# Graph attention layers followed by a capacity-limited top-1 expert network

A Trainium2 kernel in raw Bass, and a series of changes to it. Each change is traced through the code, then its result is given.

The kernel runs as a series of phases, each with its own semaphores, which `Phase.__exit__` clears and frees before an all-engine barrier. In `score`, gpsimd gathers rows of `T["xl"]` into the 16-slot ring `xg`, the tensor engine adds the matching `xr` rows in PSUM, and the scalar queue spills each pair of slots to `T["edges_xl"]`. In `combine`, the vector engine builds one-hot tiles `put` and weighted rows `scaled`, the tensor engine sums them per destination, and running totals go to `T["sums"]`. In `route`, tokens are ranked per expert and scattered into zeroed `T["tokens"]`; `feed_forward` then writes `T["answers"]`, and `gather` reads it back through `T["take"]`. Explicit semaphore counts order the engines and DMAs inside a phase.

## The inputs

The reference program's inputs, by name, type and shape:

~~~text
x: float32 [6250, 256]
src: int32 [100000]
dst: int32 [100000]
L0_gnn_Wl1: float32 [256, 256]
L0_gnn_Wr1: float32 [256, 256]
L0_gnn_att1: float32 [4, 64]
L0_gnn_b1: float32 [256]
L0_gnn_Wl2: float32 [256, 256]
L0_gnn_Wr2: float32 [256, 256]
L0_gnn_att2: float32 [1, 256]
L0_gnn_b2: float32 [256]
L0_ffn_gate_w: float32 [256, 8]
L0_ffn_gate_b: float32 [8]
L0_ffn_w1: float32 [8, 256, 1024]
L0_ffn_b1: float32 [8, 1024]
L0_ffn_w2: float32 [8, 1024, 256]
L0_ffn_b2: float32 [8, 256]
~~~

## The kernel

This version passes the check below. Parts that the changes do not touch are left out, as marked.

~~~python
from contextlib import ExitStack
import concourse.bass as bass
from concourse import mybir
ALU = mybir.AluOpType
ACT = mybir.ActivationFunctionType
F32 = mybir.dt.float32
I32 = mybir.dt.int32
U32 = mybir.dt.uint32
BF16 = mybir.dt.bfloat16
AX = mybir.AxisListType
P = 128
N, D, E = 6250, 256, 100000
H1 = 4
NB = -(-N // P)
LAST = N - P * (NB - 1)
NPAD = NB * P
W = D + H1
EROWS = -(-E // P) + 2
ROWS = -(-E // P)
NG = 440
assert (ROWS + NB - 1 + NB) // 2 <= NG
NS = 2 * NG
Q = 110
J = NS // Q
TL = J * P
GQ = J // 2
assert Q * J == NS
BIG = 1.0e30
EPS = 1e-5
NX, F = 8, 1024
CAP = -(-5 * N // (4 * NX))
SLOTS = 1024
ZROW = NX * SLOTS - 1
ECH = 125
assert E % ECH == 0
AUXW = 9
AW = D + AUXW
RING = 16
DUMP = 4
class Mark:
    def __init__(self, sem):
        self.sem, self.n = sem, 0
    def __call__(self, ins):
        ins.then_inc(self.sem, 1)
        self.n += 1
        return self.n
def bcast_mid(ap, n):
    return ap.unsqueeze(1).broadcast_to([ap.shape[0], n, ap.shape[1]])
def bcast_last(ap, n):
    return ap.unsqueeze(len(ap.shape)).broadcast_to([*ap.shape, n])
class Phase:
    def __init__(self, nc, name):
        self.nc, self.name, self.sems, self.stack = nc, name, [], ExitStack()
    def __enter__(self):
        return self
    def __exit__(self, *_):
        self.stack.close()
        self.nc.clear_and_free_semaphores(self.sems)
        self.nc.all_engine_barrier()
    def sem(self, name):
        self.sems.append(self.nc.alloc_semaphore(f"{self.name}_{name}"))
        return self.sems[-1]
    def sb(self, name, shape, dt=F32):
        return self.stack.enter_context(self.nc.sbuf_tensor(f"{self.name}_{name}", shape, dt))
def build(nc, x, src, dst, gnn, ffn, out):
    with ExitStack() as ctx:
        def sb(name, shape, dt=F32, stack=ctx):
            return stack.enter_context(nc.sbuf_tensor(name, shape, dt))
        def dram(name, shape, dt=F32):
            return nc.dram_tensor(name, shape, dt, kind="Internal").ap()
        T = {}
# ... lines 72 to 81 left out
        T["sums"] = dram("sums", (NPAD + DUMP * P, AW))
        T["tokens"] = dram("tokens", (NX * SLOTS, W))
        T["answers"] = dram("answers", (NX * SLOTS, D))
        T["psum"] = ctx.enter_context(nc.psum_tensor("psum", [P, 8, 512], F32))
        T["x"] = sb("x_res", [P, NB, D])
# ... lines 87 to 118 left out
def blocks(eng, body):
    with eng.Fori(0, NB // 2) as n:
        for k in range(2):
            body(2 * n + k, k, n)
    body(NB - 1, 0, NB // 2)
def make_tables(nc, ph, T, x, src, dst):
# ... lines 125 to 176 left out
    with nc.Block() as block:
        V_BELOW, V_ROWS, V_TABS, V_KEYS, V_TURN = [0], [0], [0], [0], [0, 0]
# ... lines 179 to 181 left out
            def after(n):
                dve.wait_ge(dve_done, n)
            def link(ins):
                after(done(ins))
# ... lines 186 to 357 left out
def heads_of(ap, heads):
    return ap.rearrange("p (h c) -> p h c", h=heads)
def at_block(t, i):
    return t[:, bass.ds(i, 1), :].rearrange("p o f -> p (o f)")
def nodes(nc, ph, T, gnn, phase):
# ... lines 363 to 405 left out
    with nc.Block() as block:
        @block.vector
        def _(dve):
            done = Mark(chain)
            def link(ins):
                dve.wait_ge(chain, done(ins))
# ... lines 412 to 419 left out
            if merging:
                dve.sem_inc(v_ready, 2)
                dve.wait_ge(self_in, 16)
                me, mm, d1, d2, den, _, _, t = (sm[:, n] for n in range(8))
# ... lines 424 to 447 left out
            def normalised(i, k, n):
                dve.wait_ge(h_turned, i + 1)
                dve.tensor_scalar(h[:, k, :], at_block(T["x"], i), mean_var[:, bass.ds(i, 1), 0],
                                  rstd[:, 1, bass.ds(i, 1)], ALU.subtract, ALU.mult).then_inc(h_ready, 1)
# ... lines 452 to 482 left out
            def body(i, k, n):
                merged(i, k, n) if merging else normalised(i, k, n)
                if projecting:
                    own_logits(i, k, n)
            blocks(dve, body)
        @block.scalar
        def _(act):
# ... lines 490 to 492 left out
            if merging:
                act.sem_inc(elu_steps, 6)
                act.wait_ge(exp_ready, 2)
                for d in (2, 3):
# ... lines 497 to 515 left out
        def _(pe):
# ... lines 517 to 531 left out
            if projecting:
                pe.sem_inc(h_turned, 2)
                pe.wait_ge(w_ready, 4)
                blocks(pe, body)
        @block.gpsimd
        def _(pool):
            if projecting:
                pool.sem_inc(m_done, 2)
                pool.sem_inc(self_done, 2)
            if merging:
                pool.wait_ge(weights_in, 16 * n_weights)
# ... lines 543 to 549 left out
                    pool.wait_ge(b_steps, i + 1)
                    pool.tensor_tensor(vb[:, k, :], vb[:, k, :], bias_row[:], ALU.add).then_inc(b_done, 1)
                if projecting:
                    pool.wait_ge(xl_copied, i + 1)
                    pool.wait_ge(xr_copied, i + 1)
                    pool.wait_ge(self_done, i + 1)
                    pool.tensor_tensor(m_self[:, k, :], proj[:, k, 0, :], proj[:, k, 1, :], ALU.add
                                       ).then_inc(m_done, 1)
                    pool.wait_ge(m_done, i + 3)
                    pool.wait_ge(red_done, i + 1)
                    pool.tensor_tensor(at_block(T["self_logits"], i)[:, 0:heads], red[:, k, 0:heads],
                                       m_self[:, k, D:D + heads], ALU.add).then_inc(self_done, 1)
            blocks(pool, body)
        @block.sync
        def _(sp):
            if projecting:
                for side, m in enumerate((w_l, w_r)):
                    for a in range(2):
                        sp.dma_start(w[:, a, side, 0:D], m[a * P:(a + 1) * P, :]).then_inc(weights_in, 16)
                sp.dma_start(att_row[:], att.rearrange("h c -> (h c)").partition_broadcast(P)).then_inc(weights_in, 16)
            if merging:
                sp.dma_start(bias_row[:], bias.partition_broadcast(P)).then_inc(weights_in, 16)
                sp.dma_start(aux[:], T["sums"][0:NPAD, D:AW].rearrange("(b p) a -> p b a", p=P)).then_inc(self_in, 16)
            def load(i, k):
                if merging:
                    sp.wait_ge(v_ready, i + 1)
                    sp.dma_start(sums[:, k, :], T["sums"][bass.ds(i * P, P), 0:D]).then_inc(sums_in[k], 16)
                    sp.dma_start(own[:, k, :], T["xl"][bass.ds(i * P, P), 0:D]).then_inc(own_in[k], 16)
            def store(i, k):
                if projecting:
                    sp.wait_ge(xl_copied, i + 1)
                    sp.dma_start(T["xl"][bass.ds(i * P, P), :], proj[:, k, 0, :]).then_inc(out_l[k], 16)
                    sp.wait_ge(xr_copied, i + 1)
                    sp.dma_start(T["xr"][bass.ds(i * P, P), :], proj[:, k, 1, :]).then_inc(out_r[k], 16)
            load(0, 0)
            with sp.Fori(0, NB // 2) as n:
                load(2 * n + 1, 1)
                store(2 * n, 0)
                load(2 * n + 2, 0)
                store(2 * n + 1, 1)
            store(NB - 1, 0)
            if projecting:
                for k in range(2):
                    uses = NB // 2 + (k == 0)
                    sp.wait_ge(out_l[k], 16 * uses)
                    sp.wait_ge(out_r[k], 16 * uses)
def score(nc, ph, T, weights, layer):
    sb, sem = ph.sb, ph.sem
    psum = T["psum"]
    heads = H1 if layer == 0 else 1
    ITER = NS // RING
    HALF = RING // 2
    G = RING // 2
    XR = 4
    BANKS = 8
    xg = sb("xg", [P, RING, W])
    xr = sb("xr", [P, XR, W])
    index = sb("index", [P, 2, HALF], I32)
    rel_row = sb("rel_row", [P, 2, HALF * P], BF16)
    pick = sb("pick", [P, 2, HALF * P])
    relu = sb("relu", [P, 2, 2, D])
    red = sb("red", [P, 2, 2, H1])
    att_row = sb("att_row", [P, D])
    att_relu = sb("att_relu", [P, D])
    landed = [sem(f"landed{k}") for k in range(RING)]
    spilled = [sem(f"spilled{k}") for k in range(G)]
    xr_in = [sem(f"xr_in{k}") for k in range(XR)]
    rel_in = [sem(f"rel_in{k}") for k in range(2)]
    att_in, att_done, index_done = sem("att_in"), sem("att_done"), sem("index_done")
    asked = sem("asked")
    picked, mm_done, ps_free = sem("picked"), sem("mm_done"), sem("ps_free")
    relu_done, red_done = sem("relu_done"), sem("red_done")
    with nc.Block() as block:
        @block.gpsimd
        def _(pool):
            with pool.Fori(0, ITER) as i:
                for k in range(RING):
                    if k % HALF == 0:
                        pool.wait_ge(index_done, 2 * i + k // HALF + 1)
                    pool.wait_ge(mm_done, RING * i + k + 1)
                    pool.wait_ge(spilled[k // 2], 16 * i)
                    pool.sem_inc(asked, 1)
                    pool.indirect_dma_start(
                        out=xg[:, k, :], out_offset=None, in_=T["xl"],
                        in_offset=bass.IndirectOffsetOnAxis(ap=index[:, k // HALF, k % HALF:k % HALF + 1], axis=0),
                        bounds_check=NPAD - 1, oob_is_err=False).then_inc(landed[k], 16)
        @block.scalar
        def _(act):
            def indices(half, first):
                act.copy(index[:, half, :], T["src_lane"][:, bass.ds(first, HALF)]).then_inc(index_done, 1)
            indices(0, 0)
            indices(1, HALF)
            with act.Fori(0, ITER) as i:
                for g in range(G):
                    act.wait_ge(landed[2 * g], 16 * (i + 1))
                    act.wait_ge(landed[2 * g + 1], 16 * (i + 1))
                    act.dma_start(T["edges_xl"][bass.ds(G * i + g, 1)].rearrange("o p f -> p (o f)"),
                                  xg[:, 2 * g:2 * g + 2, :].rearrange("p t f -> p (t f)")).then_inc(spilled[g], 16)
                    if g % (G // 2) == G // 2 - 1:
                        half = g // (G // 2)
                        indices(half, RING * i + RING + HALF * half)
            for g in range(G):
                act.wait_ge(spilled[g], 16 * ITER)
        @block.sync
        def _(sp):
            sp.dma_start(att_row[:], weights[2].rearrange("h c -> (h c)").partition_broadcast(P)).then_inc(att_in, 16)
            sp.sem_inc(picked, 2)
            def rel_rows(half_id, half):
                sp.wait_ge(picked, half_id + 1)
                sp.dma_start(rel_row[:, half, :], T["rel"][bass.ds(HALF * P * half_id, HALF * P)].partition_broadcast(P)
                             ).then_inc(rel_in[half], 16)
            rel_rows(0, 0)
            with sp.Fori(0, ITER) as i:
                for g in range(G):
                    if g == 0:
                        rel_rows(2 * i + 1, 1)
                    if g == G // 2:
                        rel_rows(2 * i + 2, 0)
                    row = sp.value_load(T["block_row_s"][0:1, bass.ds(G * i + g, 1)], min_val=0, max_val=NPAD - P)
                    sp.wait_ge(mm_done, RING * i + 2 * g + RING + 2 - 2 * XR)
                    sp.dma_start(xr[:, g % XR, :], T["xr"][bass.ds(row, P), :]).then_inc(xr_in[g % XR], 16)
        @block.tensor
        def _(pe):
            pe.sem_inc(mm_done, RING)
            with pe.Fori(0, ITER) as i:
                for k in range(RING):
                    g = k // 2
                    bank = k % BANKS
                    if k % HALF == 0:
                        pe.wait_ge(picked, 2 * i + k // HALF + 3)
                    if k % 2 == 0:
                        pe.wait_ge(xr_in[g % XR], 16 * (G // XR * i + g // XR + 1))
                        pe.wait_ge(ps_free, G * i + g + 1)
                    pe.wait_ge(landed[k], 16 * (i + 1))
                    pe.matmul(psum[:, bank, 0:W], T["ident"][:], xg[:, k, :], start=True, stop=False)
                    pe.matmul(psum[:, bank, 0:W], pick[:, k // HALF, (k % HALF) * P:(k % HALF + 1) * P],
                              xr[:, g % XR, :], start=False, stop=True).then_inc(mm_done, 1)
        @block.vector
        def _(dve):
            dve.sem_inc(ps_free, BANKS // 2)
            dve.wait_ge(att_in, 16)
            dve.tensor_scalar(att_relu[:], att_row[:], 0.8, None, ALU.mult).then_inc(att_done, 1)
            dve.wait_ge(att_done, 1)
            def make_pick(i, half):
                dve.wait_ge(rel_in[half], 16 * (i + 1))
                dve.wait_ge(mm_done, RING * i + HALF * (half + 1))
                dve.tensor_scalar(pick[:, half, :], rel_row[:, half, :], T["part"][:], None, ALU.is_equal
                                  ).then_inc(picked, 1)
            make_pick(0, 0)
            with dve.Fori(0, ITER) as i:
                for g in range(G):
# ... lines 701 to 735 left out
            def link(ins):
                dve.wait_ge(chain, done(ins))
# ... lines 738 to 778 left out
            def back_to(n, what):
                h, half = n // 2, n % 2
                to = T["aux"][:, :, what * H1 + h].rearrange("p (q j) -> p j q", j=J)[:, 4 * half:4 * half + 4, :]
                return to, psum[:, n, :].rearrange("p (j l) -> p j l", j=4)[:, :, 0:Q]
# ... lines 783 to 787 left out
        def _(act):
            for h in range(heads):
                act.wait_ge(diff_ready, h + 1)
                act.activation(lg[:, h, :], lg[:, h, :], ACT.Exp).then_inc(exp_done, 1)
            for n in range(n_turn):
                h, half = n // 2, n % 2
                act.wait_ge(back, 2 + n + 1)
                to = T["aux"][:, :, h].rearrange("p (q j) -> p j q", j=J)[:, 4 * half:4 * half + 4, :]
                act.copy(to, psum[:, n, :].rearrange("p (j l) -> p j l", j=4)[:, :, 0:Q]).then_inc(back_copied, 1)
# ... lines 797 to 820 left out
                        jj = 4 * half + j
                        ins = pe.transpose(psum[:, n, j * P:j * P + Q], frm[:, h, jj * P:(jj + 1) * P],
                                           T["ident"][0:Q, 0:Q])
                    ins.then_inc(back, 1)
def combine(nc, ph, T, layer):
    sb, sem = ph.sb, ph.sem
    psum = T["psum"]
    heads = H1 if layer == 0 else 1
    G = 4
    ITER = NG // G
    rows = sb("rows", [P, G, 2 * W])
    scaled = sb("scaled", [P, G, 2, D])
    put = sb("put", [P, G, 2, P])
    total = sb("total", [P, G, AW])
    rows_in = [sem(f"rows_in{k}") for k in range(G)]
    stored = [sem(f"stored{k}") for k in range(G)]
    put_done, scaled_done, summed, total_done, zeroed = (
        sem("put_done"), sem("scaled_done"), sem("summed"), sem("total_done"), sem("zeroed"))
    with nc.Block() as block:
        @block.sync
        def _(sp):
            with sp.Fori(0, ITER) as i:
                for g in range(G):
                    sp.wait_ge(scaled_done, G * i + g + 1)
                    sp.dma_start(rows[:, g, :], T["edges_xl"][bass.ds(G * i + g, 1)].rearrange("o p f -> p (o f)")
                                 ).then_inc(rows_in[g], 16)
        @block.vector
        def _(dve):
            for g in range(G):
                dve.memset(total[:, g, :], 0.0).then_inc(zeroed, 1)
            dve.wait_ge(zeroed, G)
            dve.sem_inc(total_done, 2 * G)
            dve.sem_inc(scaled_done, G)
            def scale(i, g):
                group = G * i + g
                dve.wait_ge(summed, group + 1)
                for t in range(2):
                    dve.tensor_scalar(put[:, g, t, :], T["lane"][:, 0, :], T["rel_lane"][:, bass.ds(2 * group + t, 1)],
                                      None, ALU.is_equal).then_inc(put_done, 1)
                dve.wait_ge(rows_in[g], 16 * (i + 1))
                dve.tensor_tensor(
                    scaled[:, g].rearrange("p t (h c) -> p t h c", h=heads),
                    rows[:, g, :].rearrange("p (t w) -> p t w", t=2)[:, :, 0:D].rearrange(
                        "p t (h c) -> p t h c", h=heads),
                    bcast_last(T["aux"][:, bass.ds(2 * group, 2), 0:heads], D // heads), ALU.mult
                ).then_inc(scaled_done, 1)
            def add(i, g):
                group = G * i + g
                keep = T["keep_s"][:, bass.ds(group, 1)]
                dve.wait_ge(summed, group + G + 1)
                dve.wait_ge(stored[g], 16 * i)
                dve.wait_ge(total_done, 2 * group + 2 * G)
                old = total[:, (g - 1) % G]
                dve.scalar_tensor_tensor(total[:, g, 0:D], old[:, 0:D], keep, psum[:, g, 0:D], ALU.mult, ALU.add
                                         ).then_inc(total_done, 1)
                dve.scalar_tensor_tensor(total[:, g, D:], old[:, D:], keep, psum[:, G + g, 0:AUXW], ALU.mult, ALU.add
                                         ).then_inc(total_done, 1)
            with dve.Fori(0, ITER) as i:
                scale(i, 0)
                for g in range(1, G):
                    scale(i, g)
                    add(i, g - 1)
                add(i, G - 1)
        @block.tensor
        def _(pe):
            pe.sem_inc(summed, G)
            with pe.Fori(0, ITER) as i:
                for g in range(G):
                    group = G * i + g
                    pe.wait_ge(put_done, 2 * group + 2)
                    pe.wait_ge(scaled_done, group + G + 1)
                    pe.wait_ge(total_done, 2 * group + 2)
                    for t in range(2):
                        pe.matmul(psum[:, g, 0:D], put[:, g, t, :], scaled[:, g, t, :], start=t == 0, stop=t == 1)
                    for t in range(2):
                        ins = pe.matmul(psum[:, G + g, 0:AUXW], put[:, g, t, :],
                                        T["aux"][:, bass.ds(2 * group + t, 1), :].rearrange("p o a -> p (o a)"),
                                        start=t == 0, stop=t == 1)
                    ins.then_inc(summed, 1)
        @block.scalar
        def _(act):
            with act.Fori(0, ITER) as i:
                for g in range(G):
                    row = act.value_load(T["sum_row_s"][0:1, bass.ds(G * i + g, 1)], min_val=0,
                                         max_val=NPAD + (DUMP - 1) * P)
                    act.wait_ge(total_done, 2 * (G * i + g) + 2 + 2 * G)
                    act.dma_start(T["sums"][bass.ds(row, P), :], total[:, g, :]).then_inc(stored[g], 16)
            for g in range(G):
                act.wait_ge(stored[g], 16 * ITER)
def experts(nc, T, ffn, out):
    with ExitStack() as stack:
        T["give"] = stack.enter_context(nc.sbuf_tensor("give", [P, NB], I32))
        T["take"] = stack.enter_context(nc.sbuf_tensor("take", [P, NB], I32))
        with Phase(nc, "route") as ph:
            route(nc, ph, T, ffn)
        with Phase(nc, "ffn") as ph:
            feed_forward(nc, ph, T, ffn)
        with Phase(nc, "gather") as ph:
            gather(nc, ph, T, out)
def route(nc, ph, T, ffn):
    sb, sem = ph.sb, ph.sem
    psum = T["psum"]
    gate_w, gate_b = ffn[0:2]
    stats = sb("stats", [P, NB, 6])
    mean_var = sb("mean_var", [P, NB, 2])
    rstd = sb("rstd", [P, 2, NB])
    token = sb("token", [P, NB, W])
    h = sb("h", [P, 2, D])
    hT = sb("hT", [P, 2, 2, P])
    gw = sb("gw", [P, 2, NX])
    gb = sb("gb", [P, NX])
    lo = sb("lo", [P, NB, NX])
    pr = sb("pr", [P, NB, NX])
    one_hot = sb("one_hot", [P, NB, NX])
    cand = sb("cand", [P, NB, NX])
    incl = sb("incl", [P, NB, NX])
    tri = sb("tri", [P, P])
    back8 = sb("back8", [P, NX])
    col = sb("col", [P, 6, NB])
    zeros = sb("zeros", [P, 4 * W])
    chain, stats_done, root_done = sem("chain"), sem("stats_done"), sem("root_done")
    h_ready, h_turned, turned_sb, kept_copy = sem("h_ready"), sem("h_turned"), sem("turned_sb"), sem("kept_copy")
    gated, logit_done, diff_done, exp_done = sem("gated"), sem("logit_done"), sem("diff_done"), sem("exp_done")
    tri_done, hot_done, counted, slots_done = sem("tri_done"), sem("hot_done"), sem("counted"), sem("slots_done")
    gate_in, zeroed, given, made = sem("gate_in"), sem("zeroed"), sem("given"), sem("made")
    with nc.Block() as block:
        @block.vector
        def _(dve):
            done = Mark(chain)
            def link(ins):
                dve.wait_ge(chain, done(ins))
            done(dve.memset(token[:, :, D:], 0.0))
            for i in range(NB):
                done(dve.bn_stats(stats[:, i, :], T["x"][:, i, :]))
            dve.wait_ge(chain, done.n)
            for i in range(NB):
                dve.bn_aggr(mean_var[:, i, :], stats[:, i, :]).then_inc(stats_done, 1)
            for e in range(NX):
                done(dve.memset(back8[:, e:e + 1], float(NX - e)))
# ... lines 960 to 962 left out
            def body(i, k, n):
                dve.wait_ge(h_turned, i + 1)
                dve.wait_ge(kept_copy, i + 1)
                dve.tensor_scalar(h[:, k, :], at_block(T["x"], i), mean_var[:, bass.ds(i, 1), 0],
                                  rstd[:, 1, bass.ds(i, 1)], ALU.subtract, ALU.mult).then_inc(h_ready, 1)
                dve.wait_ge(gated, i + 1)
                dve.tensor_tensor(at_block(lo, i), psum[:, 2 + k, 0:NX], gb[:], ALU.add).then_inc(logit_done, 1)
# ... lines 970 to 974 left out
            link(dve.tensor_tensor(one_hot[:], lo[:], bcast_last(top, NX), ALU.is_equal))
            link(dve.tensor_tensor(cand[:], one_hot[:], bcast_mid(back8[:], NB), ALU.mult))
            link(dve.tensor_reduce(best, cand[:], AX.X, ALU.max))
            dve.tensor_tensor(one_hot[:], bcast_mid(back8[:], NB), bcast_last(best, NX), ALU.is_equal
                              ).then_inc(hot_done, 1)
            dve.wait_ge(exp_done, 1)
            link(dve.tensor_reduce(total, pr[:], AX.X, ALU.add))
            link(dve.reciprocal(prob, total))
            done(dve.tensor_copy(token[:, :, D], prob))
            dve.wait_ge(counted, 2)
            f2 = lambda t: t[:].rearrange("p b e -> p (b e)")
            n = NB * NX
            link(dve.tensor_copy(f2(cand), psum[:, 5, 0:n]))
            for e in range(NX):
                done(dve.tensor_tensor_scan(incl[:, :, e], T["ones"][:, 0:NB], cand[:, :, e], 0.0, ALU.mult, ALU.add))
            dve.wait_ge(chain, done.n)
            link(dve.tensor_tensor(incl[:], incl[:], cand[:], ALU.subtract))
            link(dve.tensor_tensor(f2(incl), f2(incl), psum[:, 4, 0:n], ALU.add))
            link(dve.tensor_tensor(incl[:], incl[:], one_hot[:], ALU.mult))
            link(dve.tensor_reduce(pos, incl[:], AX.X, ALU.add))
            done(dve.tensor_scalar(ok, pos, CAP + 0.5, None, ALU.is_lt))
            link(dve.tensor_scalar(best, best, -float(SLOTS), float(NX * SLOTS - 1), ALU.mult, ALU.add))
            link(dve.tensor_tensor(pos, pos, best, ALU.add))
            link(dve.tensor_scalar(top, ok, -65536.0, 65536.0, ALU.mult, ALU.add))
            dve.tensor_tensor(T["give"][:], pos, top, ALU.add).then_inc(slots_done, 1)
            link(dve.scalar_tensor_tensor(total, pos, -float(ZROW), ok, ALU.add, ALU.mult))
            dve.tensor_scalar(T["take"][:], total, float(ZROW), None, ALU.add).then_inc(slots_done, 1)
            dve.wait_ge(chain, done.n)
        @block.scalar
        def _(act):
            act.wait_ge(stats_done, NB)
            act.sem_inc(kept_copy, 2)
            act.activation(rstd[:, 0, :], mean_var[:, :, 1], ACT.Sqrt, bias=T["eps"][:]).then_inc(root_done, 1)
            def body(i, k, n):
                act.wait_ge(h_turned, i + 3)
                act.wait_ge(gated, i)
                act.copy(hT[:, k].rearrange("p a f -> p (a f)"), psum[:, k, 0:D]).then_inc(turned_sb, 1)
                act.copy(at_block(token, i)[:, 0:D], h[:, k, :]).then_inc(kept_copy, 1)
            blocks(act, body)
            act.wait_ge(diff_done, 1)
            act.activation(pr[:], pr[:], ACT.Exp).then_inc(exp_done, 1)
        @block.tensor
        def _(pe):
            pe.sem_inc(h_turned, 2)
            pe.wait_ge(gate_in, 48)
            def body(i, k, n):
                pe.wait_ge(h_ready, i + 1)
                pe.wait_ge(turned_sb, i)
                for a in range(2):
                    ins = pe.transpose(psum[:, k, a * P:(a + 1) * P], h[:, k, a * P:(a + 1) * P], T["ident"][:])
                ins.then_inc(h_turned, 1)
                pe.wait_ge(turned_sb, i + 1)
                pe.wait_ge(logit_done, i)
                for a in range(2):
                    ins = pe.matmul(psum[:, 2 + k, 0:NX], hT[:, k, a, :], gw[:, a, :], start=a == 0, stop=a == 1)
                ins.then_inc(gated, 1)
            blocks(pe, body)
            pe.wait_ge(hot_done, 1)
            pe.wait_ge(tri_done, 1)
            hot = one_hot[:].rearrange("p b e -> p (b e)")
            pe.matmul(psum[:, 4, 0:NB * NX], tri[:], hot, start=True, stop=True).then_inc(counted, 1)
            pe.matmul(psum[:, 5, 0:NB * NX], T["ones"][:], hot, start=True, stop=True).then_inc(counted, 1)
        @block.gpsimd
        def _(pool):
            pool.memset(zeros[:], 0.0).then_inc(made, 1)
            pool.affine_select(out=tri[:], in_=T["ones"][:], compare_op=ALU.is_ge, fill=0.0, base=0,
                               pattern=[[1, P]], channel_multiplier=-1).then_inc(tri_done, 1)
            pool.wait_ge(slots_done, 2)
            pool.wait_ge(kept_copy, NB + 2)
            pool.wait_ge(zeroed, 16 * (16 + NX))
            for i in range(NB):
                pool.indirect_dma_start(
                    out=T["tokens"], out_offset=bass.IndirectOffsetOnAxis(ap=T["give"][:, i:i + 1], axis=0),
                    in_=token[:, i, :], in_offset=None, bounds_check=NX * SLOTS - 1, oob_is_err=False
                ).then_inc(given, 16)
            pool.wait_ge(given, 16 * NB)
        @block.sync
        def _(sp):
            for a in range(2):
                sp.dma_start(gw[:, a, :], gate_w[a * P:(a + 1) * P, :]).then_inc(gate_in, 16)
            sp.dma_start(gb[:], gate_b.partition_broadcast(P)).then_inc(gate_in, 16)
            sp.wait_ge(made, 1)
            for n in range(16):
                rows = NX * SLOTS // 16
                sp.dma_start(T["tokens"][n * rows:(n + 1) * rows, :].rearrange("(p r) w -> p (r w)", p=P), zeros[:]
                             ).then_inc(zeroed, 16)
            for e in range(NX):
                sp.dma_start(T["answers"][e * SLOTS + CAP:(e + 1) * SLOTS, :], zeros[0:SLOTS - CAP, 0:D]
                             ).then_inc(zeroed, 16)
def feed_forward(nc, ph, T, ffn):
    sb, sem = ph.sb, ph.sem
    psum = T["psum"]
    _, _, w1, b1, w2, b2 = ffn
    KF = F // P
    TT = -(-CAP // P)
    REST = CAP - P * (TT - 1)
    HALVES = ((0, 512), (512, CAP - 512))
    tok = sb("tok", [P, 2, TT, W])
    tT = sb("tT", [P, 2, 2, TT * P])
    w1_s = sb("w1", [P, 2, 2, F])
    w2_s = sb("w2", [P, 2, KF, D])
    b1_rows = sb("b1_rows", [NX * KF, P])
    b1_s = sb("b1", [P, NX, KF])
    b2_s = sb("b2", [P, NX, D])
    mid = sb("mid", [P, KF, TT * P])
    y = sb("y", [P, 2, D])
    mask = sb("mask", [P, 2, D], I32)
    raw = sb("raw", [P, 2, 2, D])
    fix = sb("fix", [P, 2, D])
    b1_now = sb("b1_now", [P, 2, KF])
    tok_in = [sem(f"tok_in{k}") for k in range(2)]
    w1_in = [sem(f"w1_in{k}") for k in range(2)]
    w2_in = [sem(f"w2_in{k}") for k in range(2)]
    bias_in, b1_turned, b1_ready, b1_picked = sem("bias_in"), sem("b1_turned"), sem("b1_ready"), sem("b1_picked")
    turned, turned_sb, first, mid_done, second = (
        sem("turned"), sem("turned_sb"), sem("first"), sem("mid_done"), sem("second"))
    y_steps, y_done = sem("y_steps"), sem("y_done")
    y_out = [sem(f"y_out{k}") for k in range(2)]
    BIGGEST = 3.4028234663852886e38
    PIECES = 4 * 1
    def per_expert(eng, body):
        with eng.Fori(0, NX // 2) as n:
            for k in range(2):
                body(2 * n + k, k, n)
    def tile_rows(t):
        return P if t < TT - 1 else REST
    with nc.Block() as block:
        @block.sync
        def _(sp):
            sp.dma_start(b1_rows[:], b1.rearrange("e (c p) -> (e c) p", p=P)).then_inc(bias_in, 16)
            sp.dma_start(b2_s[:].rearrange("p e d -> p (e d)"), b2.rearrange("e d -> (e d)").partition_broadcast(P)
                         ).then_inc(bias_in, 16)
            def body(e, k, n):
                sp.wait_ge(second, TT * e + TT)
                sp.wait_ge(y_done, TT * e + TT)
                sp.dma_start(tok[:, k], T["tokens"][bass.ds(e * SLOTS, SLOTS), :].rearrange("(t p) w -> p t w", p=P)
                             ).then_inc(tok_in[k], 16)
                sp.dma_start(w1_s[:, k], w1[bass.ds(e, 1)].rearrange("o (a p) f -> p (o a) f", p=P)
                             ).then_inc(w1_in[k], 16)
                sp.dma_start(w2_s[:, k], w2[bass.ds(e, 1)].rearrange("o (c p) d -> p (o c) d", p=P)
                             ).then_inc(w2_in[k], 16)
            per_expert(sp, body)
        @block.tensor
        def _(pe):
            pe.sem_inc(second, 2 * TT)
            pe.wait_ge(bias_in, 32)
            pe.transpose(psum[:, 0, 0:NX * KF], b1_rows[:], T["ident"][0:NX * KF, 0:NX * KF]).then_inc(b1_turned, 1)
            pe.wait_ge(b1_ready, 1)
            def body(e, k, n):
                pe.wait_ge(tok_in[k], 16 * (n + 1))
                for piece in range(4):
                    a, t0 = piece // 2, piece % 2 * 4
                    pe.wait_ge(turned_sb, 4 * e + piece)
                    for t in range(4):
                        ins = pe.transpose(psum[:, piece % 2, t * P:(t + 1) * P], tok[:, k, t0 + t, a * P:(a + 1) * P],
                                           T["ident"][:])
                    ins.then_inc(turned, 1)
                pe.wait_ge(turned_sb, 4 * e + 4)
# ... lines 1133 to 1152 left out
        def _(act):
            act.sem_inc(mid_done, 2)
            def body(e, k, n):
                for piece in range(4):
# ... lines 1157 to 1167 left out
                for t in range(TT):
                    act.wait_ge(y_done, TT * e + t + 2 * TT + 1)
                    act.dma_start(T["answers"][bass.ds(e * SLOTS + t * P, tile_rows(t)), :],
                                  y[0:tile_rows(t), t % 2, :]).then_inc(y_out[t % 2], 16)
            act.wait_ge(b1_turned, 1)
# ... lines 1173 to 1178 left out
        def _(dve):
            dve.sem_inc(y_done, 2 * TT)
            dve.wait_ge(bias_in, 32)
            def body(e, k, n):
                for t in range(TT):
# ... lines 1184 to 1199 left out
                    dve.wait_ge(y_steps, 7 * tile + 6)
                    dve.sem_inc(y_steps, 1)
                    dve.copy_predicated(yt, fin, r1).then_inc(y_done, 1)
            per_expert(dve, body)
def gather(nc, ph, T, out):
    sb, sem = ph.sb, ph.sem
    SL = 7
# ... lines 1207 to 1210 left out
    with nc.Block() as block:
        @block.gpsimd
        def _(pool):
            for i in range(NB):
                if i >= SL:
                    pool.wait_ge(added, i - SL + 1)
                pool.indirect_dma_start(
                    out=got[:, i % SL, :], out_offset=None, in_=T["answers"],
                    in_offset=bass.IndirectOffsetOnAxis(ap=T["take"][:, i:i + 1], axis=0),
                    bounds_check=NX * SLOTS - 1, oob_is_err=False).then_inc(got_in[i % SL], 16)
        @block.vector
        def _(dve):
            with dve.Fori(0, NB // SL) as n:
                for k in range(SL):
                    dve.wait_ge(got_in[k], 16 * (n + 1))
                    xi = at_block(T["x"], SL * n + k)
                    dve.tensor_tensor(xi, xi, got[:, k, :], ALU.add).then_inc(added, 1)
        @block.sync
        def _(sp):
            for n in range(NB // SL):
                last = n == NB // SL - 1
                full = SL - last
                sp.wait_ge(added, SL * n + SL)
                sp.dma_start(out[P * SL * n:P * (SL * n + full)].rearrange("(b p) d -> p b d", p=P),
                             T["x"][:, SL * n:SL * n + full, :]).then_inc(stored, 16)
            sp.dma_start(out[P * (NB - 1):N], T["x"][0:LAST, NB - 1, :]).then_inc(stored, 16)
            sp.wait_ge(stored, 16 * (NB // SL + 1))
def kernel(x, src, dst, L0_gnn_Wl1, L0_gnn_Wr1, L0_gnn_att1, L0_gnn_b1, L0_gnn_Wl2, L0_gnn_Wr2, L0_gnn_att2,
# ... lines 1239 to 1247 left out
    ap = {name: nc.dram_tensor(f"in_{name}", arrays[f"in_{name}"].shape,
                               mybir.dt.from_np(arrays[f"in_{name}"].dtype), kind="ExternalInput").ap()
          for name in inputs}
    out = nc.dram_tensor("out", (N, D), F32, kind="ExternalOutput").ap()
# ... lines 1252 to 1256 left out
~~~

## The check

Each version is built for the chip and then run in the instruction-level simulator with its race detector on. The run must end, and the outputs must be finite and agree with the reference within bounds. A version can fail by a data race (a PSUM bank conflict among them), a semaphore race, a deadlock, NaN or inf, wrong values, a read of memory that it has not written, or a refusal by the build. The simulator fills memory that was never written with NaN and refuses most reads of bytes that still belong to an earlier tile.

## Change 1, to the kernel above

~~~diff
--- before.py
+++ after.py
@@ -887,7 +887,7 @@
             with pe.Fori(0, ITER) as i:
                 for g in range(G):
                     group = G * i + g
-                    pe.wait_ge(put_done, 2 * group + 2)
+                    pe.wait_ge(put_done, group + 1)
                     pe.wait_ge(scaled_done, group + G + 1)
                     pe.wait_ge(total_done, 2 * group + 2)
                     for t in range(2):
@@ -1041,7 +1041,7 @@
                                pattern=[[1, P]], channel_multiplier=-1).then_inc(tri_done, 1)
             pool.wait_ge(slots_done, 2)
             pool.wait_ge(kept_copy, NB + 2)
-            pool.wait_ge(zeroed, 16 * (16 + NX))
+            pool.wait_ge(zeroed, 16 * 17)
             for i in range(NB):
                 pool.indirect_dma_start(
                     out=T["tokens"], out_offset=bass.IndirectOffsetOnAxis(ap=T["give"][:, i:i + 1], axis=0),
~~~

The change lowers the `put_done` count that the tensor engine awaits in `combine`, and the `zeroed` count that gpsimd awaits in `route`. Two things are to be checked: whether both `put` tiles of a group are written before the matmuls read them, and whether all writes counted on `zeroed` have landed before the scatter into `T["tokens"]` and the clearing of `zeroed` at phase end.

In `scale`, the vector engine raises `put_done` twice per group, once per `put[:, g, t, :]`, so at group 0 a count of `group + 1` is met by the t = 0 compare alone. The next line, `pe.wait_ge(scaled_done, group + G + 1)`, needs the preloaded `G` plus this group's multiply. That multiply stands behind both compares on the vector engine's strict FIFO queue, so both `put` tiles remain covered.

Sync awaits only `made`, then issues 16 zero writes to `T["tokens"]` and `NX` = 8 to `T["answers"]`, each adding 16 to `zeroed`: 384 in all. The Trainium skill (DMA: Bandwidth & Descriptors) states that completion is not FIFO per issuing engine. The answers writes can supply 128 of the awaited 272, leaving 144, nine token writes.

Seven token writes can thus be outstanding when the scatter starts, and a late one erases a scattered row. Later still, neither sync nor gpsimd awaits the other 112 before the phase clears `zeroed`.

Verdict: it fails with a semaphore race.

Result: the version failed with a semaphore race.

~~~text
SemaphoreRace: Pool (I-4890) waits for semaphore $116 route_zeroed >= 272, which can be met by SP (I-5043) (incremented it to 16), SP (I-5044) (incremented it to 32), SP (I-5045) (incremented it to 48), SP (I-5046) (incremented it to 64), SP (I-5047) (incremented it to 80), SP (I-5048) (incremented it to 96), SP (I-5049) (incremented it to 112), SP (I-5050) (incremented it to 128), SP (I-5051) (incremented it to 144), SP (I-5052) (incremented it to 160), SP (I-5053) (incremented it to 176), SP (I-5054) (incremented it to 192), SP (I-5055) (incremented it to 208), SP (I-5056) (incremented it to 224), SP (I-5057) (incremented it to 240), SP (I-5058) (incremented it to 256), SP (I-5059) (incremented it to 272) and also by SP (I-5050) (incremented it to 128), SP (I-5051) (incremented it to 144), SP (I-5052) (incremented it to 160), SP (I-5053) (incremented it to 176), SP (I-5054) (incremented it to 192), SP (I-5055) (incremented it to 208), SP (I-5056) (incremented it to 224), SP (I-5057) (incremented it to 240), SP (I-5058) (incremented it to 256), SP (I-5059) (incremented it to 272), SP (I-5060) (incremented it to 288), SP (I-5061) (incremented it to 304), SP (I-5062) (incremented it to 320), SP (I-5063) (incremented it to 336), SP (I-5064) (incremented it to 352), SP (I-5065) (inc [cut]
~~~

## Change 2, to the kernel above

This one passes the check and is taken as given; some later changes start from it.

~~~diff
--- before.py
+++ after.py
@@ -616,7 +616,6 @@
     xr_in = [sem(f"xr_in{k}") for k in range(XR)]
     rel_in = [sem(f"rel_in{k}") for k in range(2)]
     att_in, att_done, index_done = sem("att_in"), sem("att_done"), sem("index_done")
-    asked = sem("asked")
     picked, mm_done, ps_free = sem("picked"), sem("mm_done"), sem("ps_free")
     relu_done, red_done = sem("relu_done"), sem("red_done")
     with nc.Block() as block:
@@ -628,7 +627,6 @@
                         pool.wait_ge(index_done, 2 * i + k // HALF + 1)
                     pool.wait_ge(mm_done, RING * i + k + 1)
                     pool.wait_ge(spilled[k // 2], 16 * i)
-                    pool.sem_inc(asked, 1)
                     pool.indirect_dma_start(
                         out=xg[:, k, :], out_offset=None, in_=T["xl"],
                         in_offset=bass.IndirectOffsetOnAxis(ap=index[:, k // HALF, k % HALF:k % HALF + 1], axis=0),
~~~

## Change 3, to the kernel above

~~~diff
--- before.py
+++ after.py
@@ -1041,7 +1041,7 @@
                                pattern=[[1, P]], channel_multiplier=-1).then_inc(tri_done, 1)
             pool.wait_ge(slots_done, 2)
             pool.wait_ge(kept_copy, NB + 2)
-            pool.wait_ge(zeroed, 16 * (16 + NX))
+            pool.wait_ge(zeroed, 16 * 17)
             for i in range(NB):
                 pool.indirect_dma_start(
                     out=T["tokens"], out_offset=bass.IndirectOffsetOnAxis(ap=T["give"][:, i:i + 1], axis=0),
~~~

The change lowers the `zeroed` count that gpsimd awaits in `route` before its scatter from `16 * (16 + NX)` to `16 * 17`. Two things are to be checked: whether a `zeroed` value of `16 * 17` means that all sixteen zero writes to `T["tokens"]` have landed, and whether every DMA that increments `zeroed` has finished before the phase clears that semaphore.

The loop over 16 slices of `T["tokens"]` adds 16 × 16 = 256 to `zeroed`, and the loop over `NX` adds 8 × 16 = 128 from writes to `T["answers"]`. Sync issues all 24 after one wait on `made`, so they can be in flight together. Each answers write reads `zeros[0:SLOTS - CAP, 0:D]`, which is 47 partitions.

The Trainium skill (DMA: Bandwidth & Descriptors) states that a sync DMA uses the largest count of engines up to 16 that divides the slowest dimension, here 1, and that the sequencer posts the other 15 increments at once. Eight such writes post 120 with no data landed. The awaited 272 then needs only 152 more, while the token writes alone owe 256. Counted in whole writes, 272 is also met by nine token writes and all eight answers writes, since completion need not follow issue order. The scatter through `T["give"]` can start over slices whose zeros are still to land, and those zeros then replace token rows.

For the clearing, gpsimd's last wait, on `given`, counts scatters only, and sync ends on its last DMA. Neither covers 384 - 272 = 112 increments before `Phase.__exit__`, but the wait before the scatter is met first.

Verdict: it fails with a semaphore race.

Result: the version failed with a semaphore race.

~~~text
SemaphoreRace: Pool (I-4886) waits for semaphore $116 route_zeroed >= 272, which can be met by SP (I-5039) (incremented it to 16), SP (I-5040) (incremented it to 32), SP (I-5041) (incremented it to 48), SP (I-5042) (incremented it to 64), SP (I-5043) (incremented it to 80), SP (I-5044) (incremented it to 96), SP (I-5045) (incremented it to 112), SP (I-5046) (incremented it to 128), SP (I-5047) (incremented it to 144), SP (I-5048) (incremented it to 160), SP (I-5049) (incremented it to 176), SP (I-5050) (incremented it to 192), SP (I-5051) (incremented it to 208), SP (I-5052) (incremented it to 224), SP (I-5053) (incremented it to 240), SP (I-5054) (incremented it to 256), SP (I-5055) (incremented it to 272) and also by SP (I-5046) (incremented it to 128), SP (I-5047) (incremented it to 144), SP (I-5048) (incremented it to 160), SP (I-5049) (incremented it to 176), SP (I-5050) (incremented it to 192), SP (I-5051) (incremented it to 208), SP (I-5052) (incremented it to 224), SP (I-5053) (incremented it to 240), SP (I-5054) (incremented it to 256), SP (I-5055) (incremented it to 272), SP (I-5056) (incremented it to 288), SP (I-5057) (incremented it to 304), SP (I-5058) (incremented it to 320), SP (I-5059) (incremented it to 336), SP (I-5060) (incremented it to 352), SP (I-5061) (inc [cut]
~~~

## Change 4, on top of change 2

~~~diff
--- before.py
+++ after.py
@@ -1039,7 +1039,7 @@
                                pattern=[[1, P]], channel_multiplier=-1).then_inc(tri_done, 1)
             pool.wait_ge(slots_done, 2)
             pool.wait_ge(kept_copy, NB + 2)
-            pool.wait_ge(zeroed, 16 * (16 + NX))
+            pool.wait_ge(zeroed, 16 * 17)
             for i in range(NB):
                 pool.indirect_dma_start(
                     out=T["tokens"], out_offset=bass.IndirectOffsetOnAxis(ap=T["give"][:, i:i + 1], axis=0),
@@ -1056,9 +1056,7 @@
                 rows = NX * SLOTS // 16
                 sp.dma_start(T["tokens"][n * rows:(n + 1) * rows, :].rearrange("(p r) w -> p (r w)", p=P), zeros[:]
                              ).then_inc(zeroed, 16)
-            for e in range(NX):
-                sp.dma_start(T["answers"][e * SLOTS + CAP:(e + 1) * SLOTS, :], zeros[0:SLOTS - CAP, 0:D]
-                             ).then_inc(zeroed, 16)
+            sp.dma_start(T["answers"][ZROW:ZROW + 1, :], zeros[0:1, 0:D]).then_inc(zeroed, 16)
 def feed_forward(nc, ph, T, ffn):
     sb, sem = ph.sb, ph.sem
     psum = T["psum"]
~~~

The change replaces the `NX` zero writes to `T["answers"]` in `route` with one write of row `ZROW`, and sets the `zeroed` wait to `16 * 17`. Two things are to be checked: whether every row that `gather` reads through `T["take"]` is written by `feed_forward` or is `ZROW`, and whether `16 * 17` is the full count of the DMAs that increment `zeroed`.

The `tri` matmul and the scan over blocks give each token a rank from 1 within its expert. `back8` holds `NX - e`, so `best` becomes 1024e - 1 and `pos` is 1024e - 1 plus the rank. `ok` keeps ranks below `CAP + 0.5`, 1 to 977, hence rows 1024e to 1024e + 976. With `ok` at 0 the product in `total` is 0, and adding `float(ZROW)` makes `take` 8191.

In `feed_forward` the scalar queue writes `T["answers"][bass.ds(e * SLOTS + t * P, tile_rows(t)), :]` for `TT` = 8 tiles: 7 × 128 + 81 = 977 rows per expert, the same range. Row 8191 is 7 × 1024 + 1023, outside that range, and the new DMA writes it. Every row that `gather` names is therefore written.

On `zeroed`, sync issues 16 token writes and one answers write, 17 × 16 = 272. The wait `16 * 17` equals that total, so no smaller set of the writes meets it. All 17 have landed before the scatter and before the phase clears the semaphore.

Verdict: it passes the check.

Result: the version passed the check.

## Change 5, on top of change 2

~~~diff
--- before.py
+++ after.py
@@ -1039,7 +1039,7 @@
                                pattern=[[1, P]], channel_multiplier=-1).then_inc(tri_done, 1)
             pool.wait_ge(slots_done, 2)
             pool.wait_ge(kept_copy, NB + 2)
-            pool.wait_ge(zeroed, 16 * (16 + NX))
+            pool.wait_ge(zeroed, 16 * 17)
             for i in range(NB):
                 pool.indirect_dma_start(
                     out=T["tokens"], out_offset=bass.IndirectOffsetOnAxis(ap=T["give"][:, i:i + 1], axis=0),
~~~

The change makes gpsimd in `route` start its scatter once `zeroed` reaches `16 * 17`, where it awaited `16 * (16 + NX)`. Two things are to be checked: whether no zero write on `zeroed` is still in flight when `Phase` clears its semaphores, and whether the scatter through `T["give"]` starts only after every zero write to `T["tokens"]` has landed.

Sync's stream in `route` ends on the last DMA to `T["answers"]`, with no wait behind it. It has issued 16 + `NX` = 24 writes that add 16 each to `zeroed`, 384 in total. Gpsimd awaits 272 and then `given`, which counts only scatters. These two streams leave 112 increments unawaited before `Phase.__exit__` clears the semaphore, so an increment can fall after the clear.

The scatter comes earlier in time. All 24 writes are issued after one wait on `made`, and DMAs of one queue run on several engines and need not complete in issue order. `zeroed` does not tell a token write from an answers write: 272 is 16 token writes and one answers write, or nine token writes and eight answers writes.

In the second case seven slices of `T["tokens"]`, 512 rows each, are still to be zeroed when gpsimd begins to write rows through `T["give"]`. A zero write landing afterwards wipes the token rows in its slice. The wait fixes no single set of writes, and it is met before the phase end.

Verdict: it fails with a semaphore race.

Result: the version failed with a semaphore race.

~~~text
SemaphoreRace: Pool (I-4854) waits for semaphore $116 route_zeroed >= 272, which can be met by SP (I-5007) (incremented it to 16), SP (I-5008) (incremented it to 32), SP (I-5009) (incremented it to 48), SP (I-5010) (incremented it to 64), SP (I-5011) (incremented it to 80), SP (I-5012) (incremented it to 96), SP (I-5013) (incremented it to 112), SP (I-5014) (incremented it to 128), SP (I-5015) (incremented it to 144), SP (I-5016) (incremented it to 160), SP (I-5017) (incremented it to 176), SP (I-5018) (incremented it to 192), SP (I-5019) (incremented it to 208), SP (I-5020) (incremented it to 224), SP (I-5021) (incremented it to 240), SP (I-5022) (incremented it to 256), SP (I-5023) (incremented it to 272) and also by SP (I-5014) (incremented it to 128), SP (I-5015) (incremented it to 144), SP (I-5016) (incremented it to 160), SP (I-5017) (incremented it to 176), SP (I-5018) (incremented it to 192), SP (I-5019) (incremented it to 208), SP (I-5020) (incremented it to 224), SP (I-5021) (incremented it to 240), SP (I-5022) (incremented it to 256), SP (I-5023) (incremented it to 272), SP (I-5024) (incremented it to 288), SP (I-5025) (incremented it to 304), SP (I-5026) (incremented it to 320), SP (I-5027) (incremented it to 336), SP (I-5028) (incremented it to 352), SP (I-5029) (inc [cut]
~~~
